# A change to a kernel

A Trainium2 kernel in raw Bass. Each change is traced through the code before it is run; then its result is given, and at the end why.

## The inputs

From the reference program:

~~~python
kernel_name = 'mk_macaron_d1_jaxref_r4_f051a0'
_drawn_inputs = setup_inputs
def setup_inputs(seed: int=0):
    np.random.seed(seed)
    _w = jnp.asarray
    def _L0_attn_setup():
        import jax, jax.numpy as jnp
        import numpy as np
        B, T, D = (2, 512, 512)
        QH, KVH = (16, 4)
        HD = D // QH
        def rotate_half(x):
            d = x.shape[-1] // 2
            return jnp.concatenate([-x[..., d:], x[..., :d]], axis=-1)
        def rope_tables(head_dim, seq_len, theta=10000.0):
            freqs = 1.0 / theta ** (jnp.arange(0, head_dim, 2, dtype=jnp.float32) / head_dim)
            t = jnp.arange(seq_len, dtype=jnp.float32)
            ang = t[:, None] * freqs[None, :]
            cos = jnp.tile(jnp.cos(ang), (1, 2))
            sin = jnp.tile(jnp.sin(ang), (1, 2))
            return (cos, sin)
        def apply_rope(x, cos, sin):
            c = cos[None, None, :, :]
            s = sin[None, None, :, :]
            return x * c + rotate_half(x) * s
        key = jax.random.key(seed)
        kx, kq, kk, kv, ko = jax.random.split(key, 5)
        scale = D ** (-0.5)
        return {'x': jax.random.normal(kx, (B, T, D), dtype=jnp.float32), 'wq': jax.random.normal(kq, (D, D), dtype=jnp.float32) * scale, 'wk': jax.random.normal(kk, (D, KVH * HD), dtype=jnp.float32) * scale, 'wv': jax.random.normal(kv, (D, KVH * HD), dtype=jnp.float32) * scale, 'wo': jax.random.normal(ko, (D, D), dtype=jnp.float32) * scale}
    _L0_attn_in = _L0_attn_setup()
    def _L0_ffn_setup():
        import jax, jax.numpy as jnp
        import numpy as np
        N_EXPERTS = 8
        TOP_K = 2
        D_MODEL = 512
        D_FF = 256
        BATCH, SEQ = (2, 512)
        def _trunc_normal(key, shape, fan_in):
            std = jnp.sqrt(1.0 / 3.0) / jnp.sqrt(float(fan_in))
            return jax.random.truncated_normal(key, -2.0, 2.0, shape, dtype=jnp.float32) * std
        key = jax.random.key(seed)
        kx, kr, k1, k2, k3 = jax.random.split(key, 5)
        x = jax.random.normal(kx, (BATCH, SEQ, D_MODEL), dtype=jnp.float32)
        router_w = jax.random.uniform(kr, (N_EXPERTS, D_MODEL), dtype=jnp.float32, minval=-1.0, maxval=1.0) / jnp.sqrt(float(D_MODEL))
        w1 = _trunc_normal(k1, (N_EXPERTS, D_MODEL, D_FF), D_MODEL)
        w2 = _trunc_normal(k2, (N_EXPERTS, D_MODEL, D_FF), D_MODEL)
        w3 = _trunc_normal(k3, (N_EXPERTS, D_FF, D_MODEL), D_FF)
        return {'x': x, 'router_w': router_w, 'w1': w1, 'w2': w2, 'w3': w3}
    _L0_ffn_in = _L0_ffn_setup()
    _d = {'L0_attn_x': _L0_attn_in['x'], 'L0_attn_wq': _L0_attn_in['wq'], 'L0_attn_wk': _L0_attn_in['wk'], 'L0_attn_wv': _L0_attn_in['wv'], 'L0_attn_wo': _L0_attn_in['wo'], 'L0_ffn_router_w': _L0_ffn_in['router_w'], 'L0_ffn_w1': _L0_ffn_in['w1'], 'L0_ffn_w2': _L0_ffn_in['w2'], 'L0_ffn_w3': _L0_ffn_in['w3']}
    _x0 = _d['L0_attn_x']
    _d['L0_attn_x'] = jax.random.normal(jax.random.fold_in(jax.random.key(seed), 1), (1, 2048, 512), dtype=_x0.dtype)
    del _x0
    return _d
def setup_inputs(seed=0):
    import zlib
    import numpy as np
    out = dict(_drawn_inputs(seed))
    spreads = {}
    factors = {}
    for name, (base, spread) in spreads.items():
        noise = np.random.default_rng([zlib.crc32(name.encode()), seed]).standard_normal(out[name].shape)
        drawn = base * np.exp(spread * noise) if base else spread * noise
        out[name] = jnp.asarray(drawn.astype(out[name].dtype))
    for name, factor in factors.items():
        out[name] = (out[name] * factor).astype(out[name].dtype)
    return out
~~~

## The kernel

This version passes the check below. Parts that the changes do not touch are left out, as marked.

~~~python
from contextlib import ExitStack
import concourse.bass as bass
from concourse import mybir
P = 128
T = 2048
D = 512
NT = T // P
NE = 8
FF = 256
NJ = 39
QH = 16
HD = 32
# ... lines 13 to 15 left out
NG = 4
# ... lines 17 to 46 left out
A_V = A_K + 32 * KB1
A_T = A_V + 8 * KB1
E_SMALL = A_V + 2912
E_BIG = E_SMALL + 8000
KEEP = 222912
END = 229344
# ... lines 53 to 65 left out
class Area:
    def __init__(self, nc, at, end):
        self.nc, self.at, self.end = nc, at, end
    def __call__(self, name, shape, dt=F32):
        n = 2 if dt == BF16 else 4
        for d in shape[1:]:
            n *= d
        t = self.nc.alloc_sbuf_tensor_at(name, shape, dt, offset=self.at)
        self.at += -(-n // 32) * 32
        assert self.at <= self.end, (name, self.at, self.end)
        return t
# ... lines 77 to 80 left out
    def set_banks(self, ids, at=0):
# ... lines 82 to 91 left out
def router_memory(f, area, small, nx):
    R = Box()
    R.f, R.nx, R.nt = f, nx, 4 * nx
    R.XN = area(f"XN{f}", [P, 4 * nx, D])
    R.xT = area(f"xT{f}", [P, R.nt, D])
    R.lg = R.xT[:, 0, 0:P] if f else small("lg", [P, P])[:]
    R.st = small(f"st{f}", [P, 4, 6])
    R.mv = small(f"mv{f}", [P, 4, 2])
    R.sm = small(f"sm{f}", [P, 4, 4])
    R.M8 = small(f"M8{f}", [P, NT, 8])
    R.I8 = small(f"I8{f}", [P, NT, 8], U32)
    return R
def weight_memory(nc, f, at_hi, at_up, at_down):
    W = Box()
    W.WH = nc.alloc_sbuf_tensor_at(f"WH{f}", [P, NE * 2048], F32R, offset=at_hi)
    W.WR = nc.alloc_sbuf_tensor_at(f"WR{f}", [P, NE * 2048], F32, offset=at_up)
    W.WL = nc.alloc_sbuf_tensor_at(f"WL{f}", [P, NE * 2048], F32R, offset=at_up)
    W.W3 = nc.alloc_sbuf_tensor_at(f"W3_{f}", [P, NE * 1024], F32, offset=at_down)
    W.K = nc.alloc_sbuf_tensor_at(f"KF{f}", [P, C_ZERO], F32, offset=A_V)
    return W
def route_memory(nc, f):
    r = Box()
    big = Area(nc, E_BIG, KEEP)
    r.LL = big(f"LL{f}", [P, 2 * NT, P])
    r.HV = big(f"HV{f}", [P, 2 * NT, 3, NJ])
    small = Area(nc, E_SMALL, E_BIG)
    r.wd = small(f"wd{f}", [P, 3, NT])
    r.OH = small(f"OH{f}", [P, 2, NT, NE])
    r.A = small(f"A{f}", [P, NT, NE], BF16)
    r.cm = small(f"cm{f}", [P, NE, 16])
    r.c8 = small(f"c8{f}", [P, NE, NE])
    r.ba = small(f"ba{f}", [P, NE])
    r.SL = small(f"SL{f}", [P, NT, NE])
    r.SI = small(f"SI{f}", [P, 2 * NT], I32)
    r.cj = small(f"cj{f}", [P, NJ, NE])
    r.EI = small(f"EI{f}", [P, NJ], I32)
    r.TD = small(f"TD{f}", [P, NJ])
    r.TI = small(f"TI{f}", [P, NJ], U32)
    r.TK = small(f"TK{f}", [P, NJ], U32)
    if f == 0:
        r.DI = small("DI0", [P, NJ], U32)
    else:
        r.TF = small("TF1", [P, NJ])
        r.DI2 = small("DI1", [P, 2, NJ], U32)
    r.DW = small(f"DW{f}", [P, NJ])
    return r
def route_banks(g):
    ps = Box()
    a, b = bk(g, 6), bk(g, 7)
    ps.OH = a[:, 0:256].rearrange("p (k i e) -> p k i e", k=2, e=NE)
    ps.HF = a[:, 256:320].rearrange("p (h n) -> p h n", h=2)
    ps.HI = a[:, 320:384].bitcast(I32).rearrange("p (h n) -> p h n", h=2)
    ps.WV = a[:, 384:416].rearrange("p (h n) -> p h n", h=2)
    ps.tok = a[:, 416:448]
    ps.IF = a[:, 448:480].rearrange("p (k i) -> p k i", k=2)
    ps.SF = a[:, 480:512]
    ps.we = b[:, 0:16]
    ps.M1 = b[:, 64:80]
    ps.tl = b[:, 80:88]
    ps.en = b[:, 88:96]
    ps.EF = b[:, 96:96 + NJ]
    return ps
def expert_memory(nc, f):
    x = Box()
    t = Area(nc, E_BIG, KEEP)
    x.XG = t(f"XG{f}", [P, NG, D])
    x.XH = t(f"XH{f}", [P, D], F32R)
    x.XL = t(f"XL{f}", [P, D], F32R)
    x.G1 = t(f"G1{f}", [P, FF])
    x.GG = t(f"GG{f}", [P, FF])
    x.GH = t(f"GH{f}", [P, FF], F32R)
    x.GL = t(f"GL{f}", [P, FF], F32R)
    x.DH = t(f"DH{f}", [P, 2, D], F32R)
    x.DL = t(f"DL{f}", [P, 2, D], F32R)
    x.Y = t(f"Y{f}", [P, 3, D])
    return x
def memory(nc, ctx, g):
    ctx.enter_context(nc.sbuf_tensor("fence", [P, (END - BASE) // 4 - 8], F32))
    keep = Area(nc, KEEP, END)
    g.Kc = keep("K", [P, C_PAD + 2])
    g.KB = keep("KB", [P, CBW], BF16)
    g.RT = keep("RT", [P, 4 * HD])
    g.PM = keep("PM", [P, 2, 16, 4])
    g.NM = keep("NM", [P, 16])
    g.M2 = keep("M2", [P, 4, 2, 4], F32R)
# ... lines 177 to 182 stand in the diff
    g.R0 = router_memory(0, low, Area(nc, E_BIG, KEEP), 2)
    g.W = [weight_memory(nc, 0, Q0, Q2, A_K), weight_memory(nc, 1, Q3, Q1, Q0)]
    g.r = [route_memory(nc, f) for f in range(2)]
    g.x = [expert_memory(nc, f) for f in range(2)]
    g.Qs = [nc.alloc_sbuf_tensor_at(f"Qs{b}", [P, QH, BQ], F32R, offset=Q0 + 32 * KB1 * b) for b in range(NB)]
# ... lines 188 to 204 stand in the diff
    p.WL = late("WQL", [P, 4, 768], F32R)
    p.XH = late("XHA", [P, 2, D], F32R)
    p.XL = late("XLA", [P, 2, D], F32R)
    a = g.a = Box()
    t = Area(nc, A_T, KEEP)
    a.P4 = [t(f"P4{i}", [P, 4, BQ]) for i in range(2)]
    ot0 = t("OT0", [P, 4, BQ])
    a.WO = t("WO", [P, 4, D])
    a.R = t("R", [P, 4, 4])
    low = Area(nc, Q0, Q1)
    a.XO = low("XO", [P, 4, D])
    a.OTs = [ot0, low("OT1", [P, 4, BQ])]
    g.R1 = router_memory(1, low, t, 1)
    big = Area(nc, Q1, Q2)
    a.P4 += [big(f"P4{i}", [P, 4, BQ]) for i in range(2, 4)]
    a.CH = [big(f"CH{i}", [P, 4, BQ]) for i in range(2)]
def dve_stats(g, R, x4, c):
    ins = g.nc.vector.bn_stats(R.st[:, c, :], x4[:, c, :])
    ins.then_inc(g.dv.sem, 1)
    g.dv.up()
def dve_variance(g, R, c0, c1, k):
    s, dve, dv, sm = g.s, g.nc.vector, g.dv, R.sm
    dve.wait_ge(dv.sem, dv.n)
    for c in range(c0, c1):
        dve.bn_aggr(R.mv[:, c, :], R.st[:, c, :]).then_inc(dv.sem, 1)
        dv.up()
    dve.wait_ge(dv.sem, dv.n)
    dve.tensor_scalar(sm[:, 0, c0:c1], R.mv[:, c0:c1, 1], 1e-5, None, ALU.add).then_inc(s(f"var{R.f}"), 1)
def dve_solve(g, R, c0, c1, k):
    g.nc.vector.wait_ge(g.s(f"sd{R.f}"), k + 1)
    newton = dve_newton_of_one if c1 == c0 + 1 else dve_newton
    newton(g, *(R.sm[:, j, c0:c1] for j in range(4)))
def dve_newton(g, var, sd, y, t):
    dve, dv = g.nc.vector, g.dv
    dve.reciprocal(y, sd).then_inc(dv.sem, 1)
    dve.wait_ge(dv.sem, dv.up())
    dve.tensor_tensor(t, y, y, ALU.mult).then_inc(dv.sem, 1)
    dve.wait_ge(dv.sem, dv.up())
    dve.tensor_tensor(t, t, var, ALU.mult).then_inc(dv.sem, 1)
    dve.wait_ge(dv.sem, dv.up())
    dve.tensor_scalar(t, t, -0.5, 1.5, ALU.mult, ALU.add).then_inc(dv.sem, 1)
    dve.wait_ge(dv.sem, dv.up())
    dve.tensor_tensor(y, y, t, ALU.mult).then_inc(dv.sem, 1)
    dve.wait_ge(dv.sem, dv.up())
def dve_newton_of_one(g, var, sd, y, t):
    dve, dv = g.nc.vector, g.dv
    dve.reciprocal(y, sd).then_inc(dv.sem, 1)
    dve.wait_ge(dv.sem, dv.up())
    dve.tensor_scalar(t, y, y, var, ALU.mult, ALU.mult).then_inc(dv.sem, 1)
    dve.wait_ge(dv.sem, dv.up())
    dve.tensor_scalar(t, t, -0.5, 1.5, ALU.mult, ALU.add).then_inc(dv.sem, 1)
    dve.wait_ge(dv.sem, dv.up())
    dve.tensor_scalar(y, y, t, None, ALU.mult).then_inc(dv.sem, 1)
    dve.wait_ge(dv.sem, dv.up())
def act_sqrt(g, R, c0, c1, k):
    s, act = g.s, g.nc.scalar
    act.wait_ge(s(f"var{R.f}"), k + 1)
    act.activation(R.sm[:, 1, c0:c1], R.sm[:, 0, c0:c1], ACT.Sqrt).then_inc(s(f"sd{R.f}"), 1)
def dve_room(g, R, q):
    s, dve, old = g.s, g.nc.vector, q - R.nx
    if old >= 0:
        dve.wait_ge(s(f"xst{R.f}_{old % R.nx}"), 16 * (old // R.nx + 1))
        bank, use = g.ring.where[("turn", R.f, 4 * old + 3)]
        dve.wait_ge(s(f"full{bank}"), use + 1)
def dve_scale(g, R, q, x4, c):
    o = 4 * q % (4 * R.nx)
    g.nc.vector.tensor_scalar(R.XN[:, o + c, :], x4[:, c, :], R.mv[:, c, 0:1], R.sm[:, 2, c:c + 1],
                              ALU.subtract, ALU.mult).then_inc(g.s(f"xn{R.f}"), 1)
def sp_store_xn(g, R, q):
    s, sp = g.s, g.nc.sync
    o = 4 * q % (4 * R.nx)
    sp.wait_ge(s(f"xn{R.f}"), 4 * q + 4)
    sp.dma_start(g.xnd[R.f][512 * q:512 * q + 512, :].rearrange("(i p) d -> p i d", p=P),
                 R.XN[:, o:o + 4, :]).then_inc(s(f"xst{R.f}_{q % R.nx}"), 16)
def pe_take(g, key):
    bank, use = g.ring.where[key]
    if use:
        g.nc.tensor.wait_ge(g.s(f"free{bank}"), use)
    return bank
def pe_turn(g, R, i):
# ... lines 285 to 292 left out
def act_turn(g, R, i):
# ... lines 294 to 299 left out
    act.copy(R.xT[:, i % R.nt, :], bk(g, bank)).then_inc(s(f"free{bank}"), 1)
def pe_logits(g, R, q):
# ... lines 302 to 305 left out
    for c0, c1, k in [(0, 3, k) for k in range(4)] + [(3, 4, k) for k in range(4)]:
# ... lines 307 to 310 left out
        for c in range(c0, c1):
            ins = pe.matmul(bk(g, bank)[32 * c:32 * c + 32, 0:P], g.RT[:, k * HD:k * HD + HD],
                            R.xT[:, (4 * q + c) % R.nt, k * P:k * P + P], start=(k == 0), stop=(k == 3))
# ... lines 314 to 336 left out
def first_order():
    def turns(q):
        return [("turn", 0, 4 * q + c) for c in range(4)]
    order = turns(0) + turns(1)
    for q in range(4):
        order += [("logits", 0, q), ("best", 0, q)] + (turns(q + 2) if q < 2 else [])
# ... lines 343 to 346 left out
def sp_first(g):
    s, sp, d = g.s, g.nc.sync, g.d
    x = d["L0_attn_x"].rearrange("b t d -> (b t) d")
    for q in range(4):
        if q:
            sp.dma_start(g.X[:, 4 * q:4 * q + 4, :],
                         x[512 * q:512 * q + 512, :].rearrange("(i p) d -> p i d", p=P)).then_inc(s(f"x{q}"), 16)
        else:
            for i in range(4):
                sp.dma_start(g.X[:, i, :], x[P * i:P * i + P, :]).then_inc(s(f"x0_{i}"), 16)
# ... lines 357 to 392 left out
def dve_first(g):
    s, dve, R = g.s, g.nc.vector, g.R0
    for q in range(4):
        x4 = g.X[:, 4 * q:4 * q + 4, :]
# ... lines 397 to 415 left out
def load_up(g, f, eng, lo, hi):
    for e in ORDER[f][lo:hi]:
        for h, w in enumerate((g.d["L0_ffn_w1"], g.d["L0_ffn_w2"])):
# ... lines 419 to 425 left out
def act_high(g, f, i):
# ... lines 427 to 429 left out
    act.copy(g.W[f].WH[:, c], g.W[f].WR[:, c]).then_inc(s(f"hi{f}"), 1)
def low_part(g, f, i, eng):
    e = ORDER[f][i]
    c = slice(e * 2048, e * 2048 + 2048)
    return eng.tensor_tensor(g.W[f].WL[:, c], g.W[f].WR[:, c], g.W[f].WH[:, c].bitcast(F32), ALU.subtract)
# ... lines 435 to 442 left out
def dve_route(g, f, R, low_in_between):
# ... lines 444 to 452 left out
    dve.tensor_tensor(r.wd[:, 0, :], ps.M1, M8[:, :, 0], ALU.subtract).then_inc(rt.sem, 1)
# ... lines 454 to 470 left out
    dve.tensor_reduce(ps.tl, r.cm[:], AX.X, ALU.add).then_inc(rt.sem, 1)
# ... lines 472 to 475 left out
    dve.tensor_reduce(r.ba[:], r.c8[:], AX.X, ALU.add).then_inc(rt.sem, 1)
# ... lines 477 to 486 left out
    dve.tensor_reduce(ps.SF.rearrange("p (k i) -> p k i", k=2), r.OH[:], AX.X, ALU.add).then_inc(rt.sem, 1)
# ... lines 488 to 527 left out
    dve.tensor_reduce(ps.EF, r.cj[:], AX.X, ALU.add).then_inc(rt.sem, 1)
# ... lines 529 to 535 left out
    if f == 0:
        dve.scalar_tensor_tensor(out=r.TD[:], in0=sl[:, 2 * NJ:3 * NJ], scalar=1.0, in1=K[:, C_SPARE:C_SPARE + NJ],
                                 op0=ALU.subtract, op1=ALU.mult)
        dve.tensor_copy(r.TI[:], sl[:, 0:NJ]).then_inc(rt.sem, 1)
        dve.wait_ge(rt.sem, rt.up())
        dve.tensor_scalar(r.TK[:], r.TI[:], T - 1, None, ALU.bitwise_and).then_inc(rt.sem, 1)
# ... lines 542 to 563 left out
    s, pe, r, at = g.s, g.nc.tensor, g.r[f], g.routed[f]
    one = g.KB[:, CB_ONE:CB_ONE + P]
# ... lines 566 to 585 left out
def all_written(g, wait):
    for j in range(NJ - 3, NJ):
        wait(*written(g, j))
def pool_experts(g, f, before_adding):
    s, pool, r, x = g.s, g.nc.gpsimd, g.r[f], g.x[f]
    b = f * NJ
    def gather(j):
        if j >= NG:
            pool.wait_ge(s("xgT"), b + j - NG + 1)
        pool.indirect_dma_start(
            out=x.XG[:, j % NG, :], out_offset=None, in_=g.xnd[f][:, :],
            in_offset=bass.IndirectOffsetOnAxis(ap=r.TK[:, j:j + 1], axis=0)).then_inc(s(f"xg{f}_{j % NG}"), 16)
# ... lines 598 to 601 left out
    for j in range(NG - 1):
        gather(j)
    def write(j):
        pool.wait_ge(s("y"), b + j + 1)
        pool.indirect_dma_start(
            out=g.yd[:, :], out_offset=bass.IndirectOffsetOnAxis(ap=r.DI[:, j:j + 1], axis=0),
# ... lines 608 to 618 left out
    gather(NG - 1)
    pool.wait_ge(s(f"route{f}"), g.routed[f]["DI"])
    for j in range(NJ):
        if f == 0:
            if j + NG < NJ:
                gather(j + NG)
            write(j)
        else:
            add(j, 0)
            if j + NG < NJ:
                gather(j + NG)
            add(j, 1)
def pe_experts(g, f):
# ... lines 632 to 635 left out
    def transp(j):
        pe.wait_ge(s(f"xg{f}_{j % NG}"), 16 * (j // NG + 1))
# ... lines 638 to 641 left out
        for k in range(4):
            ins = pe.transpose(bk(g, 0)[:, k * P:k * P + P], x.XG[:, j % NG, k * P:k * P + P], ident)
        ins.then_inc(s("xgT"), 1)
    def up(j):
# ... lines 646 to 652 left out
        for n, (part, w) in enumerate(((x.XH, W.WH), (x.XH, W.WL), (x.XL, W.WH))):
# ... lines 654 to 670 left out
    def down(j):
# ... lines 672 to 677 left out
        if j < NJ - 1:
            for n, (part, w) in enumerate(((x.GH, x.DH), (x.GH, x.DL), (x.GL, x.DH))):
# ... lines 680 to 698 left out
def act_experts(g, f):
    s, act, r, x, W = g.s, g.nc.scalar, g.r[f], g.x[f], g.W[f]
    b = f * NJ
    def high(j):
        act.wait_ge(s("xgT"), b + j + 1)
# ... lines 704 to 733 left out
def dve_experts(g, f):
# ... lines 735 to 737 left out
    def low(j):
        dve.wait_ge(s("xh"), b + j + 1)
        dve.tensor_tensor(x.XL[:], bk(g, 0), XHf, ALU.subtract).then_inc(s("xl"), 1)
# ... lines 741 to 745 left out
    def turned(j):
# ... lines 747 to 749 left out
        dve.tensor_tensor(x.GL[:], bk(g, 1)[:, 0:FF], GHf, ALU.subtract).then_inc(s("gl"), 1)
    def split(j):
        e = dve.value_load(r.EI[0:1, j:j + 1], min_val=0, max_val=NE - 1)
        for k in range(2):
            dve.wait_ge(s("dh"), bd + 2 * j + k + 1)
            ins = dve.tensor_tensor(x.DL[:, k, :], W.W3[:, bass.ds(e * 1024 + k * 512, 512)], DHf[:, k, :],
                                    ALU.subtract)
# ... lines 757 to 777 left out
def sp_start_sums(g):
    s, sp, d = g.s, g.nc.sync, g.d
    sp.dma_start(g.out[T:T + P, :], d["consts"][:, C_ZERO:C_ZERO + D]).then_inc(s("dump"), 16)
# ... lines 781 to 790 left out
def dve_top(g, key):
# ... lines 792 to 798 left out
    if k < b:
        dve.tensor_reduce(dst, bk(g, bank)[:, 0:n], AX.X, ALU.max).then_inc(s(f"free{bank}"), 1)
# ... lines 801 to 804 left out
def dve_found(g, G):
    s, dve, dv = g.s, g.nc.vector, g.dv
    M2f = g.M2[:].bitcast(F32)
    b0, u0 = g.ring.where[tops_of(G)[-1]]
    dve.wait_ge(s(f"free{b0}"), u0 + 1)
    dve.tensor_reduce(g.NM[:], g.PM[:, G % 2, :, 0:G // 4 + 1], AX.X, ALU.max, negate=True).then_inc(dv.sem, 1)
    dve.wait_ge(dv.sem, dv.up())
    if G:
        b1, u1 = g.ring.where[("found", G - 1)]
        dve.wait_ge(s(f"full{b1}"), u1 + 1)
    nm = g.NM[:].rearrange("p (h c) -> p c h", c=4)
    dve.tensor_copy(g.M2[:, :, 0, :], nm).then_inc(dv.sem, 1)
    dve.wait_ge(dv.sem, dv.up())
    dve.tensor_tensor(g.M2[:, :, 1, :], nm, M2f[:, :, 0, :], ALU.subtract).then_inc(s("m2"), 1)
def pe_found(g, G):
    s, pe = g.s, g.nc.tensor
    M2f = g.M2[:].bitcast(F32)
    pe.wait_ge(s("m2"), G + 1)
    bank = pe_take(g, ("found", G))
    for c in range(4):
        ins = pe.transpose(bk(g, bank)[0:8, c * P:c * P + P], M2f[:, c, :, :].rearrange("p a h -> p (a h)"), g.ident)
    ins.then_inc(s(f"full{bank}"), 1)
def act_found(g, G):
    s, act = g.s, g.nc.scalar
    bank, use = g.ring.where[("found", G)]
    act.wait_ge(s(f"full{bank}"), use + 1)
    act_shared(g, ("found", G))
    act.copy(g.mT[:], bk(g, bank)[0:8, :]).then_inc(s(f"free{bank}"), 1)
def act_shared(g, key):
    at = g.shared.index(key)
    if at == 0:
        return
    kind, G = g.shared[at - 1]
    if kind == "found":
        g.nc.scalar.wait_ge(g.s("md"), 16 * G + 16)
    else:
        bank, use = g.ring.where[("tsum", G)]
        g.nc.scalar.wait_ge(g.s(f"full{bank}"), use + 1)
def sp_found(g, G):
    s, sp, md = g.s, g.nc.sync, g.md[G]
    bank, use = g.ring.where[("found", G)]
    h = G % 4 * 4
    sp.wait_ge(s(f"free{bank}"), use + 1)
    sp.dma_start(md, g.mT[:].bitcast(F32)).then_inc(s("md"), 16)
    sp.wait_ge(s("md"), 16 * G + 16)
    if G >= 4:
        sp.wait_ge(s(f"top{G % 4}"), 16 * (G // 4))
    sp.dma_start(g.Qs[G // 4][96:98, h:h + 4, :].bitcast(F32),
                 md.rearrange("(a h) n -> a h n", a=2)).then_inc(s(f"top{G % 4}"), 16)
def in_parts(i):
    return 1 <= i < 14
def project_plan(g):
    ring = g.ring
    ring.set_banks([5, 6, 7])
    ahead = [key for G in range(4) for key in tops_of(G)]
    g.fill = {i: [] for i in range(NT + 1)}
    g.found = {i: [] for i in range(NT + 1)}
    told = 0
    for i in range(NT + 1):
        if i < NT:
            total = 24 if in_parts(i) else 8
            for done in range(1, total + 1):
                if (total - done) % (total // 8) == 0 and done > total // 4 and i > 4 and ahead:
                    g.fill[i].append((done, ahead.pop(0)))
                    ring.take(g.fill[i][-1][1])
        else:
            for key in ahead:
                g.fill[i].append((0, key))
                ring.take(key)
            ahead = []
        if i >= 1:
            for q in range(5):
                ring.take(("stack", i - 1, q))
        if told < (64 - len(ahead)) // 16:
            g.found[i].append(told)
            ring.take(("found", told))
            told += 1
    assert told == 4
    g.shared = [("found", G) for G in range(4)]
def turned_from_n(g, i):
    bank, use = g.ring.where[("stack", i, 4)]
    return g.s(f"full{bank}"), use + 1
def halves_on(g, i, n):
# ... lines 888 to 916 stand in the diff
def pool_project(g):
# ... lines 918 to 927 stand in the diff
        for h in range(2):
            if h:
                pool.wait_ge(*halves_on(g, i, 1))
# ... lines 931 to 936 stand in the diff
    Nf = p.N[:].bitcast(F32)
    hd = lambda ap: ap.rearrange("p (h d) -> p h d", d=HD)
    all_written(g, dve.wait_ge)
    def norm(i):
        b = i % 4
        if i < 4:
            dve.wait_ge(s(f"xa{b}"), 16)
            dve.wait_ge(s(f"st{i}"), 32)
            for h in range(2):
                dve.tensor_tensor(p.X[:, b, :], p.X[:, b, :], p.ST[:, 2 * i + h, :], ALU.add).then_inc(dv.sem, 1)
                dve.wait_ge(dv.sem, dv.up())
        else:
            dve.wait_ge(*halves_on(g, i, 2))
        dve.bn_stats(p.st[:], p.X[:, b, :]).then_inc(dv.sem, 1)
        dve.wait_ge(dv.sem, dv.up())
        dve.bn_aggr(p.mv[:, b, :], p.st[:]).then_inc(dv.sem, 1)
        dve.wait_ge(dv.sem, dv.up())
        dve.tensor_scalar(p.sm[:, 0:1], p.mv[:, b, 1:2], 1e-5, None, ALU.add).then_inc(s("pvar"), 1)
    def scale(i):
        b = i % 4
        v, sd, y, u = (p.sm[:, j:j + 1] for j in range(4))
        dve.wait_ge(s("psd"), i + 1)
        dve_newton_of_one(g, v, sd, y, u)
        dve.tensor_scalar(p.X[:, b, :], p.X[:, b, :], p.mv[:, b, 0:1], y, ALU.subtract, ALU.mult).then_inc(s("pxn"), 1)
    def low(i):
        dve.wait_ge(s("pxT"), i + 1)
        if in_parts(i - 2):
            dve.wait_ge(s("pP"), i - 1)
        dve.tensor_tensor(p.XL[:, i % 2, :], bk(g, 4), p.XH[:, i % 2, :].bitcast(F32), ALU.subtract).then_inc(s("pxl"), 1)
    def rope_split(i):
        b = i % 3
        flat = g.bank[i % 2][:].rearrange("p a n -> p (a n)")
        qk = hd(flat[:, 0:640])
        turn = lambda lo: p.cs[:, b, lo:lo + 16].unsqueeze(1).to_broadcast([P, 20, 16])
        dve.wait_ge(s("pP"), i + 1)
        dve.wait_ge(s(f"cs{b}"), 16 * (i // 3 + 1))
        if i:
            dve.wait_ge(s("pN"), i)
        dve.tensor_tensor(hd(p.t1[:]), qk, p.cs[:, b, 0:32].unsqueeze(1).to_broadcast([P, 20, HD]), ALU.mult)
        dve.tensor_tensor(hd(p.t2[:])[:, :, 0:16], qk[:, :, 16:32], turn(32), ALU.mult)
        dve.tensor_tensor(hd(p.t2[:])[:, :, 16:32], qk[:, :, 0:16], turn(48), ALU.mult).then_inc(s("rope"), 1)
        dve.wait_ge(s("rope"), i + 1)
        dve.tensor_tensor(p.t1[:], p.t1[:], p.t2[:], ALU.add).then_inc(s("rsum"), 1)
        if in_parts(i + 1):
            low(i + 1)
        r = hd(p.t1[:])
        if i + 2 < NT:
            scale(i + 2)
        dve.wait_ge(s("rsum"), i + 1)
        dve.wait_ge(s("ndup"), i + 1)
        if i:
# ... lines 988 to 1003 stand in the diff
def act_project(g):
    s, act, p = g.s, g.nc.scalar, g.p
    hd = lambda ap: ap.rearrange("p (h d) -> p h d", d=HD)
    act.activation(g.NM[:, 0:1], g.Kc[:, C_ID:C_ID + 1], ACT.Sqrt)
    all_written(g, act.wait_ge)
    def root(i):
        act.wait_ge(s("pvar"), i + 1)
        act.activation(p.sm[:, 1:2], p.sm[:, 0:1], ACT.Sqrt).then_inc(s("psd"), 1)
    def turned(i):
        act.wait_ge(s("paT"), i + 1)
        if i:
            act.wait_ge(s("pP"), i)
        act.copy(p.XH[:, i % 2, :] if in_parts(i) else p.xT[i], bk(g, 4)).then_inc(s("pxT"), 1)
    def stack(i):
        for q in range(5):
            bank, use = g.ring.where[("stack", i, q)]
            act.wait_ge(s(f"full{bank}"), use + 1)
            src = bk(g, bank)[0:96, :].rearrange("p (h n) -> p h n", h=4)
            if q < 4:
                dst = g.Qs[i // 4][0:96, 4 * q:4 * q + 4, (i % 4) * P:(i % 4) * P + P]
            else:
                dst = g.Ks[0:96, :, i * P:i * P + P]
            act.copy(dst, src).then_inc(s(f"free{bank}"), 1)
    def doubled(i):
        flat = g.bank[i % 2][:].rearrange("p a n -> p (a n)")
        act.wait_ge(s("rope"), i + 1)
        act.copy(g.V[:, i, :], flat[:, 640:768]).then_inc(s("pv"), 1)
        r = hd(p.t1[:])
        act.wait_ge(s("rsum"), i + 1)
        if i:
            act.wait_ge(*turned_from_n(g, i - 1))
        act.copy(p.N[:, 0:16, 0:64].rearrange("p h (a d) -> p h a d", a=2),
                 r[:, 0:16, :].unsqueeze(2).to_broadcast([P, 16, 2, HD]))
        act.copy(p.N[:, 16:20, :].rearrange("p h (a d) -> p h a d", d=HD)[:, :, 0:3:2, :],
                 r[:, 16:20, :].unsqueeze(2).to_broadcast([P, 4, 2, HD])).then_inc(s("ndup"), 1)
    root(0)
    turned(0)
    root(1)
    act.wait_ge(s("wqkv"), 48)
    for o, n in ((0, 512), (512, 256)):
        act.copy(p.WH[:, :, o:o + n], p.WQ[:, :, o:o + n]).then_inc(s("wqh"), 1)
# ... lines 1045 to 1054 stand in the diff
            act_found(g, G)
        if i == NT - 1:
            act.wait_ge(s("pxn"), NT)
            act.activation(p.sm[:, 1:2], p.sm[:, 0:1], ACT.Exp)
def pe_project(g):
    s, pe, p, ident = g.s, g.nc.tensor, g.p, g.ident
    Nf = p.N[:].bitcast(F32)
    def transp(i):
        pe.wait_ge(s("pxn"), i + 1)
        if i:
            pe.wait_ge(s("pxT"), i)
            if in_parts(i - 1):
                pe.wait_ge(s("pxl"), i - 1)
        for k in range(4):
            ins = pe.transpose(bk(g, 4)[:, k * P:k * P + P], p.X[:, i % 4, k * P:k * P + P], ident)
        ins.then_inc(s("paT"), 1)
    def qkv(i):
        pe.wait_ge(s("pxT"), i + 1)
        if i == 0:
            pe.wait_ge(s("wqkv"), 48)
        if i >= 2:
            pe.wait_ge(s("rope"), i - 1)
            pe.wait_ge(s("pv"), i - 1)
        if in_parts(i):
            passes = ((p.XH[:, i % 2, :], p.WH), (p.XH[:, i % 2, :], p.WL), (p.XL[:, i % 2, :], p.WH))
        else:
            passes = ((p.xT[i], p.WQ),)
        tops = dict(g.fill[i])
        total, done = 8 * len(passes), 0
        for j, (part, w) in enumerate(passes):
            if in_parts(i):
                if j == 0 and i == 1:
                    pe.wait_ge(s("wqh"), 2)
                elif j == 1 and i == 1:
                    pe.wait_ge(s("wql"), 2)
                elif j == 2:
                    pe.wait_ge(s("pxl"), i)
            for o, n in ((0, 512), (512, 256)):
                for k in range(4):
                    ins = pe.matmul(g.bank[i % 2][:, o // 512, 0:n], part[:, k * P:k * P + P], w[:, k, o:o + n],
                                    start=(j == 0 and k == 0), stop=(j == len(passes) - 1 and k == 3))
                    done += 1
                    if done == total:
                        ins.then_inc(s("pP"), 1)
                    if done in tops:
                        if i == 5 and done == min(tops):
                            for q in range(5):
                                b0, u0 = g.ring.where[("stack", 3, q)]
                                pe.wait_ge(s(f"free{b0}"), u0 + 1)
                        pe_top(g, tops[done])
    def stack(i):
        pe.wait_ge(s("pN"), i + 1)
        for q in range(5):
            bank = pe_take(g, ("stack", i, q))
            for h in range(4):
                ins = pe.transpose(bk(g, bank)[0:96, h * P:h * P + P], Nf[:, 4 * q + h, :], ident)
            ins.then_inc(s(f"full{bank}"), 1)
    transp(0)
    for i in range(NT + 1):
        if i < NT:
            qkv(i)
        if i == NT:
            for _, key in g.fill[NT]:
                pe_top(g, key)
        if i + 1 < NT:
            transp(i + 1)
        if i >= 1:
            stack(i - 1)
        for G in g.found[i]:
            pe_found(g, G)
def first(b, k):
    return max(0, k - 4 * b) * P
TILES = [(G, k) for G in range(4 * NB) for k in range(4 * (G // 4) + 4)]
LAST = {G: n for n, (G, k) in enumerate(TILES)}
MASKED = {n: i for i, n in enumerate(n for n, (G, k) in enumerate(TILES) if k >= G // 4 * 4)}
ADDED = ((), (), (0, 1, 3, 4, 6), (0, 1, 3, 4, 6, 7, 9))
LINKS = {n: i for i, n in enumerate(n for n, (G, k) in enumerate(TILES) if k in ADDED[G // 4][1:])}
SUMMED = {n: i for i, n in enumerate(n for n, (G, k) in enumerate(TILES) if k not in ADDED[G // 4])}
def buffer_of(n):
    return n % 2 if TILES[n][0] < 8 else n % 4
# ... lines 1135 to 1138 left out
    at = ADDED[G // 4].index(k)
# ... lines 1140 to 1147 left out
def attend_plan(g):
# ... lines 1149 to 1158 left out
    for n, (G, k) in enumerate(TILES):
# ... lines 1160 to 1224 left out
def all_projected(g, wait):
    wait(g.s("kone"), KVH)
    wait(g.s("ones"), 1)
# ... lines 1228 to 1230 left out
def pe_attend(g):
# ... lines 1232 to 1242 left out
    def weigh(n):
# ... lines 1244 to 1254 left out
        if last and ADDED[b]:
            pe.wait_ge(s("link"), LINKS[n - k + ADDED[b][-1]] + 1)
            for h in range(4):
                ins = pe.matmul(bk(g, 4)[32 * h:32 * h + 32, :], g.ones[:], a.CH[G % 2][:, h, :], start=False, stop=False)
            ins.then_inc(s("chain"), 1)
        if n in SUMMED:
# ... lines 1261 to 1263 left out
            for h in range(4):
                ins = pe.matmul(bk(g, 4)[32 * h:32 * h + 32, o:BQ], g.ones[:], a.P4[buffer_of(n)][:, h, o:BQ],
                                start=fresh, stop=last)
            ins.then_inc(s("sum"), 1)
    def tsum(key):
        bank = pe_take(g, key)
        pe.wait_ge(s("sm"), key[1] + 1)
        for c in range(4):
            ins = pe.transpose(bk(g, bank)[:, c * P:c * P + P], g.SM[:, c * P:c * P + P], ident)
# ... lines 1273 to 1282 left out
    def proj(key):
# ... lines 1284 to 1293 left out
        if b == 3 and c < 3:
            pe.wait_ge(s("norm"), c + 1)
# ... lines 1296 to 1322 left out
def act_attend(g):
# ... lines 1324 to 1337 left out
    def out(G):
# ... lines 1339 to 1346 left out
        act.copy(g.SM[:], bk(g, 4)).then_inc(s("sm"), 1)
# ... lines 1348 to 1363 left out
def pool_attend(g):
# ... lines 1365 to 1376 left out
        to, one = a.CH[G % 2], a.P4[buffer_of(n)]
        two = a.P4[buffer_of(n - k + ADDED[b][0])] if new else to
# ... lines 1379 to 1386 left out
    for step in g.plan:
# ... lines 1388 to 1393 left out
        elif step[0] == "xoy":
# ... lines 1395 to 1399 left out
            pool.dma_start(a.XO[:], g.yd[T * h + BQ * b:T * h + BQ * b + BQ, :].rearrange("(i p) d -> p i d", p=P),
# ... lines 1401 to 1403 left out
def dve_attend(g):
# ... lines 1405 to 1424 left out
    def even(key):
# ... lines 1426 to 1433 left out
        for c in range(4):
            v = slice(c * P, c * P + P)
            ins = dve.tensor_tensor(o[:, v], o[:, v], bk(g, bank)[:, v], ALU.mult)
            ins.then_inc(s("norm") if c < 3 else s(f"free{bank}"), 1)
# ... lines 1438 to 1471 left out
def sp_attend(g):
    s, sp, d, a = g.s, g.nc.sync, g.d, g.a
    all_projected(g, sp.wait_ge)
    sp.dma_start(a.WO[:], d["L0_attn_wo"].rearrange("(k p) n -> p k n", p=P)).then_inc(s("wo"), 16)
    def rows(t, b):
        return t[BQ * b:BQ * b + BQ, :].rearrange("(i p) d -> p i d", p=P)
    for step in g.plan:
# ... lines 1479 to 1481 left out
        elif kind == "xo":
# ... lines 1483 to 1486 left out
            sp.dma_start(a.XO[:], rows(d["L0_attn_x"].rearrange("b t d -> (b t) d"), b)).then_inc(s("xo"), 16)
        elif kind == "store":
            bank, use = g.ring.where[("proj", b, 3)]
            sp.wait_ge(s(f"free{bank}"), use + 1)
            sp.dma_start(rows(g.out, b), a.XO[:]).then_inc(s("stored"), 16)
# ... lines 1492 to 1504 left out
    s, sp = g.s, g.nc.sync
# ... lines 1506 to 1509 left out
def build(nc, d, out):
    ctx = ExitStack()
    with ctx:
# ... lines 1513 to 1517 left out
        g.xnd = [nc.dram_tensor(f"xn_{f}", [T, D], F32, kind="Internal").ap() for f in range(2)]
        g.yd = nc.dram_tensor("y", [2 * T + 3 * P, D], F32, kind="Internal").ap()
# ... lines 1520 to 1527 left out
        pe, act, dve, pool, sp = nc.tensor, nc.scalar, nc.vector, nc.gpsimd, nc.sync
# ... lines 1529 to 1554 left out
        all_written(g, pe.wait_ge)
# ... lines 1556 to 1577 left out
def consts():
# ... lines 1579 to 1581 left out
    k[:, C_PAD] = T + np.arange(P)
    k[:, C_PAD + 1] = -k[:, C_PAD]
    k[:, C_SPARE:C_SPARE + NJ] = -(2 * T + np.arange(P)[:, None] + P * (np.arange(NJ) % 3)[None, :])
# ... lines 1585 to 1590 left out
def consts_b():
# ... lines 1592 to 1594 left out
    kb[:, CB_U:CB_U + P] = np.triu(np.ones((P, P)), 1)
# ... lines 1596 to 1598 left out
def rope_table():
    import numpy as np
    fr = np.float32(1.0) / np.float32(10000.0) ** (np.arange(0, HD, 2, dtype=np.float32) / np.float32(HD))
    ang = np.arange(T, dtype=np.float32)[:, None] * fr[None, :].astype(np.float32)
    c, s = np.cos(ang), np.sin(ang)
    return np.concatenate([c, c, -s, s], axis=1).astype(np.float32)
def router_rows(w):
    import numpy as np
    r = np.zeros((D, HD), np.float32)
    r[:, 0:NE] = np.asarray(w).T
    return r
def kernel(**inputs):
# ... lines 1611 to 1621 left out
    out = nc.dram_tensor("out", [T + P, D], mb.dt.float32, kind="ExternalOutput").ap()
    build(nc, aps, out)
    r = run_bass_kernel_spmd(nc, [arrays], core_ids=[0])
    return r.results[0]["out"][:T].reshape(1, T, D)
~~~

## The check

Each version is built for the chip and then run in the instruction-level simulator with its race detector on. The run must end, and the outputs must be finite and agree with the reference within bounds. A version can fail by a data race, a semaphore race, a deadlock, NaN or inf, wrong values, a read of memory that it has not written, or a refusal by the build. The simulator fills memory that was never written with NaN and refuses most reads of bytes that still belong to an earlier tile. The race detector takes semaphore waits and drains, with what follows from them, as order. Queue order serves between TensorE's matmuls and transposes, except in the row-tile case below; on another engine it does not order a compute instruction's write after an earlier compute instruction's read, whatever the distance. It also counts as data races, when nothing orders them, two engines on one PSUM bank and 32-partition quadrant, reads included; two matmuls from different row tiles of one tiling mode into one bank and quadrant; and two Pool instructions in which different Q7 cores both read or both write the same 16 partitions, the cores being counted from each operand's start partition. A wait on an engine's compute instruction covers its earlier compute instructions. Most reads of SBUF or PSUM bytes last written under another tensor's name are refused, padding included.

## Change 1, to the kernel above

~~~diff
--- before.py
+++ after.py
@@ -177,6 +177,7 @@
     g.mT = nc.alloc_sbuf_tensor_at("mT", [8, BQ], F32R, offset=keep.at)
     g.SM = keep("SM", [P, BQ])
     g.ones = keep("ones", [P, HD])
+    cs = keep("cs", [P, 3, 64])
     g.ident = g.Kc[:, C_ID:C_ID + P]
     low = Area(nc, Q0, Q2)
     g.X = low("X0", [P, NT, D])
@@ -188,17 +189,18 @@
     g.Ks = nc.alloc_sbuf_tensor_at("Ks", [P, KVH, T], F32R, offset=A_K)
     g.V = nc.alloc_sbuf_tensor_at("V", [P, NT, P], F32, offset=A_V)
     p = g.p = Box()
-    t = Area(nc, A_T, KEEP)
-    p.WQ = t("WQ", [P, 4, 768])
-    p.X = t("XA", [P, 4, D])
-    p.cs = t("cs", [P, 3, 64])
-    p.xT = {0: g.SM[:], 14: p.X[:, 1, :], 15: p.X[:, 2, :]}
-    p.t1 = t("t1", [P, 640])
-    p.t2 = t("t2", [P, 640])
-    p.N = t("NA", [P, 20, 96], F32R)
+    p.cs = cs
+    t = Area(nc, A_T, E_BIG)
     p.st = t("stA", [P, 6])
     p.mv = t("mvA", [P, 4, 2])
     p.sm = t("smA", [P, 4])
+    p.t1 = t("t1", [P, 640])
+    t = Area(nc, E_BIG, KEEP)
+    p.X = t("XA", [P, NG, D])
+    p.xT = {0: g.SM[:], 14: p.X[:, 1, :], 15: p.X[:, 2, :]}
+    p.WQ = t("WQ", [P, 4, 768])
+    p.t2 = t("t2", [P, 640])
+    p.N = t("NA", [P, 20, 96], F32R)
     p.ST = Area(nc, Q2, Q3)("ST", [P, 8, D])
     late = Area(nc, Q3, A_K)
     p.WH = late("WQH", [P, 4, 768], F32R)
@@ -888,29 +890,33 @@
     return g.s(f"on{i % 4}"), 32 * (i // 4 - 1) + 16 * n
 def sp_project(g):
     s, sp, d, p = g.s, g.nc.sync, g.d, g.p
-    all_written(g, sp.wait_ge)
     x = d["L0_attn_x"].rearrange("b t d -> (b t) d")
     def rows(i):
         if i >= 4:
             sp.wait_ge(s("paT"), i - 3)
         sp.dma_start(p.X[:, i % 4, :], x[i * P:i * P + P, :]).then_inc(s(f"xa{i % 4}"), 16)
-        if i < 4:
-            for h in range(2):
-                sp.dma_start(p.ST[:, 2 * i + h, :], g.yd[T * h + i * P:T * h + i * P + P, :]).then_inc(s(f"st{i}"), 16)
+    def halves(i):
+        for h in range(2):
+            sp.dma_start(p.ST[:, 2 * i + h, :], g.yd[T * h + i * P:T * h + i * P + P, :]).then_inc(s(f"st{i}"), 16)
     def turns(i):
         if i >= 3:
             sp.wait_ge(s("rope"), i - 2)
         sp.dma_start(p.cs[:, i % 3, :], d["rope"][i * P:i * P + P, :]).then_inc(s(f"cs{i % 3}"), 16)
-    rows(0)
+    for i in range(3):
+        turns(i)
+    for j in range(NJ - NG, NJ):
+        sp.wait_ge(s("xgT"), j + 1)
+        rows(j % NG)
+    all_written(g, sp.wait_ge)
+    halves(0)
     for name, o, n in (("wq", 0, 512), ("wk", 512, 128), ("wv", 640, 128)):
         sp.dma_start(p.WQ[:, :, o:o + n], d[f"L0_attn_{name}"].rearrange("(k p) n -> p k n", p=P)).then_inc(s("wqkv"), 16)
-    turns(0)
     for i in range(1, 4):
-        rows(i)
-    for i in range(1, NT + 4):
-        if 4 <= i < NT:
-            rows(i)
-        if i < NT:
+        halves(i)
+    for i in range(2, NT + 4):
+        if 4 <= i + 2 < NT:
+            rows(i + 2)
+        if 3 <= i < NT:
             turns(i)
         for G in g.found.get(i - 3, ()):
             sp_found(g, G)
@@ -918,10 +924,6 @@
     s, pool, p = g.s, g.nc.gpsimd, g.p
     all_written(g, pool.wait_ge)
     pool.memset(g.ones[:], 1.0).then_inc(s("ones"), 1)
-    for j, (o, n) in enumerate(((0, 512), (512, 256))):
-        pool.wait_ge(s("wqh"), j + 1)
-        pool.tensor_tensor(p.WL[:, :, o:o + n], p.WQ[:, :, o:o + n], p.WH[:, :, o:o + n].bitcast(F32),
-                           ALU.subtract).then_inc(s("wql"), 1)
     for i in range(4, NT):
         b = i % 4
         pool.wait_ge(s(f"xa{b}"), 16 * (i // 4 + 1))
@@ -931,6 +933,10 @@
             pool.dma_start(p.X[:, b, :], g.yd[T * h + i * P:T * h + i * P + P, :], accum_op=ALU.add).then_inc(
                 halves_on(g, i, h + 1)[0], 16)
         if 6 <= i < 6 + KVH:
+            if i == 6:
+                pool.wait_ge(s("ones"), 1)
+            else:
+                pool.wait_ge(s("kone"), i - 6)
             pool.memset(g.Ks[96:98, i - 6, :].bitcast(F32), 1.0).then_inc(s("kone"), 1)
 def dve_project(g):
     s, dve, dv, p = g.s, g.nc.vector, g.dv, g.p
@@ -988,16 +994,23 @@
             dve.wait_ge(*turned_from_n(g, i - 1))
         dve.tensor_tensor(p.N[:, 0:16, 64:96], r[:, 0:16, :], Nf[:, 0:16, 0:32], ALU.subtract)
         dve.tensor_tensor(p.N[:, 16:20, 32:64], r[:, 16:20, :], Nf[:, 16:20, 0:32], ALU.subtract).then_inc(s("pN"), 1)
+    def weights():
+        for j, (o, n) in enumerate(((0, 512), (512, 256))):
+            dve.wait_ge(s("wqh"), j + 1)
+            dve.tensor_tensor(p.WL[:, :, o:o + n], p.WQ[:, :, o:o + n], p.WH[:, :, o:o + n].bitcast(F32),
+                              ALU.subtract).then_inc(s("wql"), 1)
     norm(0)
     scale(0)
     norm(1)
     scale(1)
+    norm(2)
+    weights()
     for i in range(NT + 1):
         for _, key in g.fill[i]:
             dve_top(g, key)
         for G in g.found[i]:
             dve_found(g, G)
-        if i + 2 < NT:
+        if i and i + 2 < NT:
             norm(i + 2)
         if i < NT:
             rope_split(i)
@@ -1045,10 +1058,10 @@
     for i in range(NT + 1):
         if i + 1 < NT:
             turned(i + 1)
+        if i >= 1:
+            stack(i - 1)
         if i + 2 < NT:
             root(i + 2)
-        if i >= 1:
-            stack(i - 1)
         if i < NT:
             doubled(i)
         for G in g.found[i]:
~~~

### Trace

1. The diff in order.
   - `cs` moves from the attention area into `keep`: [P,3,64] fp32, 768 bytes per partition.
   - `st`, `mv`, `sm`, `t1` go to A_T..E_BIG. `X`, `WQ`, `t2`, `N` start at E_BIG.
   - `sp_project`: `turns(0..2)` and `rows` of the first four slots are issued before `all_written`, the rows behind `xgT`. `halves` is split off, and `rows(i + 2)` is issued at trip i.
   - `pool_project`: the WL subtraction goes, and waits on `ones`/`kone` come before the Ks memsets.
   - `dve_project`: `norm(2)` and `weights()` run before the loop, and trip 0 skips `norm`.
   - `act_project`: `stack(i - 1)` precedes `root(i + 2)`.

2. Small area. A_T = A_V + 8192 (KB1 is 1024, since Qs holds 16*512*4 = 32768 bytes per 32*KB1). E_BIG = A_V + 2912 + 8000 = A_V + 10912, so the area has 2720 bytes. Needed: st 32, mv 32, sm 32, t1 2560 = 2656. It fits.

3. Large area. X 8192, WQ 12288, t2 2560, N 7680 = 30720. The passing code puts LL (16384) and HV (32*3*39*4 = 14976), 31360 in all, between the same E_BIG and KEEP. It fits.

4. Does `keep` still fit? It has END - KEEP = 6432 bytes. RT 512, PM 512, NM 64, M2 128, SM 2048, ones 128 and cs 768 make 4160, leaving 2272 for K and KB. C_PAD and CBW are in left-out lines. The visible contents are an identity (512) and two pad columns in K, and `CB_U` and `CB_ONE` (256 each) in KB. That total cannot be formed, so a residue of doubt stays. Nothing printed contradicts the fit.

5. Who else owns A_T onward during FFN 0? In `route_memory`, f=0: wd 192, OH 1216, A 1472, cm 1984, c8 2240, ba 2272, SL 2784, SI 2912, cj 4160, EI 4320, TD 4480, TI 4640, TK 4800, DI 4960, DW 5120. A_T is offset 5280 of that area, so live route data are untouched. V ends exactly at A_T.

6. Early rows. XG0 is [P,4,D] at E_BIG and XA has the same shape there, so slots coincide. SP runs j = 35, 36, 37, 38, waits `xgT` >= 36, 37, 38, 39, and writes slots 3, 0, 1, 2. Is an XG slot still live? The printed reader is `pe.transpose(bk(g, 0)..., x.XG[:, j % NG, ...])`, whose last increments `xgT`. PE had waited for that gather. The next gather of slot 3 would be j = 39, barred by `if j + NG < NJ`. Slot 0 holds j = 36 and is released only at 37. The overwrites are ordered. `rows(j % NG)` has i < 4, so it adds no `paT` wait.

7. Early `turns`: cs bytes are new at the end of `keep` and nobody else writes them. Slot 0 is reused by `turns(3)` behind `rope` >= 1, whose increment sits on the last of three DVE reads in `rope_split(0)`. That covers the earlier ones. `cs0` goes 16, then 32, with the 16-waiter already past. It closes.

8. `halves` writes ST in Q2, the old WR0/WL0 area, and reads `yd`. It follows `all_written`, which covers the last writes of y and so the last PE reads. WQ overlaps XH through part of DL, and its DMA is behind the same wait.

9. SP loop by hand. i=2: `rows(4)`, waits `paT` 1. i=3: `rows(5)` on `paT` 2, `turns(3)` on `rope` 1. i=8: `rows(10)` on `paT` 7, `turns(8)` on `rope` 6. i=13: `rows(15)` on `paT` 12. i=15: `turns(15)` on `rope` 13. i=19: `found[16]`. Can `sp_found` block a row that DVE needs first? At SP trip i it serves `found[i - 3]`, after `rows(i + 2)` is issued. The engines' trip i-3 needs only rows up to i-1. No cycle. Trip 1, now skipped, held only what moved earlier and `found.get(-2)`.

10. `xa` counting: `rows(4)` raises xa0 to 32 after `paT` 1, which follows `pxn` 1 and therefore DVE's wait for 16. No mixed increments.

11. DVE start: norm 0, scale 0, norm 1, scale 1, norm 2, weights. `norm(2)` overwrites sm column 0; act's Sqrt of the old value was awaited through `psd` 2 and DVE's reads through `dv`. `weights()` waits `wqh` 1, 2. Act gives these after `root(0)`, `turned(0)` (PE `transp(0)`, from `pxn` 1), `root(1)` (pvar 2) and `wqkv` 48. None needs weights. pvar 3 is awaited in Act trip 0, and `scale(2)` occurs in `rope_split(0)`. Trip 1 does norm 3, so counts stay one per row.

12. WL on DVE: both operands and output are SBUF at partition 0, one quadrant start, with the fp32r output form that `low` also uses. WQ arrival is covered through `wqkv` then `wqh`. PE waits `wql` 2 at i=1, pass 1. Two increments still come.

13. Act order. Could `stack(i - 1)` before `root(i + 2)` close a cycle? Trip 4: Act `stack(3)` needs PE `qkv(4)`, `transp(5)` (pxn 6, from `rope_split(3)`), pxl 4 (`low(4)`, also `rope_split(3)`) and `pN` 4. DVE trip 4 can then be stuck in `scale(6)` on psd 7, which none of these needs. Banks held by tops are freed by `dve_top` at the head of the trip, before the scale. At i = 13, `stack(12)` writes Qs3 over WH/WL, behind PE's `full`, which follows `qkv(13)`, their last reader. At i = 16 only `stack(15)` is left. No cycle.

14. Pool: the ones memset covers 128 partitions from 0; the Ks memset starts at 96, so other cores write 96..97 in the detector's counting. The removed subtraction took its waits along. Does the new code order anything? The tensors differ in bytes, and the Trainium skill's GPSIMD page says consecutive Pool instructions are no barrier between cores, but a completion wait is. `ones` >= 1 at i=6 and `kone` 1, 2, 3 at i=7..9 supply it.

15. New overlap with attention: P40 spans A_T..A_T+8192 and now covers sm. Act's final Exp writes sm at trip 15, then `stack(15)` copies raise `free`. `all_projected`'s last lines are left out. PE must have the last Ks tile before finishing the scores, and those frees cover the earlier Exp. t1's last readers precede `pN` 16 and hence PE `stack(15)`. WO overlaps t2 and N, as the old WO did (24576..32768 against old t2 and N). The old sm at A_T+34112 lay beyond all attention tensors, so this overlap is genuinely new. The wait that shields the first P40 write is in unseen lines, so a little doubt stays.

16. Weighing. The riskiest new access is SP's load into XA while FFN 0 still runs. `sp.wait_ge(s("xgT"), j + 1)` closes it, with the slots agreeing. What remains is unseen: K plus KB against 2272 bytes, and the last lines of `all_projected`. No traced step fails, so the forecast is that the version passes.

Verdict before the run: it passes the check (chance of passing: 84 in 100).

### Result

The version passed the check. It also gave the right result on a Trainium2 chip.

## Why change 1 passed

A near version failed with a data race:

~~~text
RaceCondition: Serialization hazard (Pool instruction with Q7 core 6 writing SBUF partitions 96-111 then Pool instruction with Q7 core 0 writing SBUF partitions 96-111): the earlier instruction is Pool instruction #112 and engine Pool is only synchronized with Pool instructions through #33 when the current instruction issues; two Q7 cores both reading, or both writing, the same 16 SBUF partitions at the same time can corrupt data and hang the Pool engine (seen on trn2 hardware). Make the Pool engine wait for the earlier instruction's completion before it issues the current one.
Earlier instruction:
[cut]
~~~

From that version to this one:

~~~diff
--- before.py
+++ after.py
@@ -934,4 +934,8 @@
                 halves_on(g, i, h + 1)[0], 16)
         if 6 <= i < 6 + KVH:
+            if i == 6:
+                pool.wait_ge(s("ones"), 1)
+            else:
+                pool.wait_ge(s("kone"), i - 6)
             pool.memset(g.Ks[96:98, i - 6, :].bitcast(F32), 1.0).then_inc(s("kone"), 1)
 def dve_project(g):
~~~

The weakest place is the Pool queue. `pool.memset(g.ones[:], 1.0)` starts at partition 0, so Q7 core 6 writes partitions 96-111. `pool.memset(g.Ks[96:98, i - 6, :]...)` starts at 96, so core 0 writes there. The message gives the rule: two cores must not both write the same 16 partitions unless Pool first waits for the earlier instruction. Different bytes do not excuse it.

Before the change the order came indirectly. Pool's subtraction incremented `wql`. PE's `qkv(1)` waited for 2 of it before `transp(2)` raised `paT` to 3. SP needed that count for `rows(6)`, and Pool at i=6 waited for that row's `xa2`. Moving the subtraction to DVE cut the chain.

The near version differs only in lacking the added waits, and its message names exactly core 6 then core 0 on 96-111. Instruction #112 is likely the `ones` memset. `pool.wait_ge(s("ones"), 1)` restores the order. The `kone` waits separate memsets that all start at 96, so the same core writes the same partitions; by the message's rule they are likely unnecessary.

SP's early loads into XA are also held: slots 3, 0, 1, 2 wait for `xgT` 36 to 39.

The trace in hindsight. The forecast was right. Step 14 decided it: it found the core mismatch and the `ones` wait that closes it, though it did not trace the lost `wql` to `paT` to `xa2` chain and ranked the XA load as riskier.
Step 8 is false in "WQ overlaps XH through part of DL": XH, XL, G1, GG, GH, GL and DH total 12288 bytes, so WQ ends exactly where DL begins; its wait still covers the overlap.
Steps 4 and 15 rested partly on left-out lines: the sizes of K and KB, and the last lines of `all_projected`. The pass settles that `keep` fits, and that the checker finds the reuse of sm by P40 ordered.

To carry over. When work moves off the Pool queue, check whether its semaphore was also what ordered earlier Pool instructions before later ones with another start partition, and whether Pool now waits for the earlier one directly.
